# A change to a kernel

A Trainium2 kernel in Tile for eight cores. Each change is traced through the code before it is run; then its result is given, and at the end why.

## The inputs

From the reference program:

~~~python
kernel_name = 'mk_adj_resnorm_d1_adj_512_f7b6cd'
_drawn_inputs = setup_float32
def setup_float32(seed: int = 0):
    np.random.seed(seed)
    _w = jnp.asarray
    def _rec_inputs():
        import jax
        import jax.numpy as jnp
        _gk = jax.random.key(0)
        x = 7.34e-05 + 1 * jax.random.normal(jax.random.fold_in(_gk, 1), (16, 1024, 512), jnp.float32)
        _a = jax.random.bernoulli(jax.random.fold_in(_gk, 2), 0.03125, (1024, 1024))
        _a = jnp.logical_or(_a, jnp.swapaxes(_a, -1, -2))
        _a = jnp.logical_or(_a, jnp.eye(1024, dtype=bool))
        _af = _a.astype(jnp.float32)
        adj = _af
        return x, adj
    x, adj = _rec_inputs()
    def _L0_gnn_setup():
        import jax, jax.numpy as jnp
        import numpy as np
        B, N, D, H = (16, 1025, 512, 8)
        LN_EPS = 1e-05
        def _make_mask(key, n):
            n_proto = n - 1
            adj = jax.random.bernoulli(key, 0.03, (n_proto, n_proto)).astype(jnp.float32)
            adj = jnp.clip(adj + adj.T + jnp.eye(n_proto, dtype=jnp.float32), 0.0, 1.0)
            mask = jnp.zeros((n, n), dtype=jnp.float32)
            mask = mask.at[0, :].set(1.0).at[:, 0].set(1.0)
            mask = mask.at[1:, 1:].set(adj)
            return mask
        key = jax.random.key(0)
        ks = jax.random.split(key, 7)
        s = 1.0 / np.sqrt(D)
        return {'x': jax.random.normal(ks[0], (B, N, D), dtype=jnp.float32), 'w_qkv': jax.random.uniform(ks[1], (D, 3 * D), dtype=jnp.float32, minval=-s, maxval=s), 'w_proj': jax.random.uniform(ks[2], (D, D), dtype=jnp.float32, minval=-s, maxval=s), 'b_proj': jnp.zeros((D,), dtype=jnp.float32), 'ln_gamma': jnp.ones((D,), dtype=jnp.float32), 'ln_beta': jnp.zeros((D,), dtype=jnp.float32), 'attn_mask': _make_mask(ks[3], N)}
    _L0_gnn_all = _L0_gnn_setup()
    _L0_gnn_in = {k: v for k, v in _L0_gnn_all.items() if k in ('w_qkv', 'w_proj', 'b_proj', 'ln_gamma', 'ln_beta', )}
    del _L0_gnn_all
    return {
        "x": x,
        "adj": adj,
        "L0_gnn_w_qkv": _L0_gnn_in["w_qkv"],
        "L0_gnn_w_proj": _L0_gnn_in["w_proj"],
        "L0_gnn_b_proj": _L0_gnn_in["b_proj"],
        "L0_gnn_ln_gamma": _L0_gnn_in["ln_gamma"],
        "L0_gnn_ln_beta": _L0_gnn_in["ln_beta"],
    }
def setup_float32(seed=0):
    import zlib
    import numpy as np
    out = dict(_drawn_inputs(seed))
    spreads = {'L0_gnn_b_proj': (0.0, 0.1), 'L0_gnn_ln_gamma': (1.0, 0.2), 'L0_gnn_ln_beta': (0.0, 0.1)}
    factors = {}
    for name, (base, spread) in spreads.items():
        noise = np.random.default_rng([zlib.crc32(name.encode()), seed]).standard_normal(out[name].shape)
        drawn = base * np.exp(spread * noise) if base else spread * noise
        out[name] = jnp.asarray(drawn.astype(out[name].dtype))
    for name, factor in factors.items():
        out[name] = (out[name] * factor).astype(out[name].dtype)
    return out
def setup_inputs():
    return {k: jnp.asarray(v).astype(jnp.bfloat16) for k, v in setup_float32(0).items()}
~~~

## The kernel

This version passes the check below. Parts that the changes do not touch are left out, as marked.

~~~python
import concourse.bass as bass
import concourse.tile as tile
from concourse import mybir
from concourse.libnrt import ArmIdentity
from concourse.kernels.custom_comms.mesh import tile_mesh_allgather_device
from concourse.kernels.custom_comms.operand import get_peer_info
BF = mybir.dt.bfloat16
F32 = mybir.dt.float32
ALU = mybir.AluOpType
ACTF = mybir.ActivationFunctionType
D = 512
N = 1024
H = 8
HD = 64
NT = 8
KT = 4
# ... lines 17 to 21 left out
def kernel(tc, ins, outs):
    nc = tc.nc
    x, adj = ins["x"], ins["adj"]
    wqkv, wproj = ins["L0_gnn_w_qkv"], ins["L0_gnn_w_proj"]
    bproj, gam, bet = ins["L0_gnn_b_proj"], ins["L0_gnn_ln_gamma"], ins["L0_gnn_ln_beta"]
    out = outs[0]
    import contextlib
    with contextlib.ExitStack() as st:
        const = st.enter_context(tc.tile_pool(name="const", bufs=1))
        ptp = st.enter_context(tc.tile_pool(name="ptp", bufs=3))
        work = st.enter_context(tc.tile_pool(name="work", bufs=3))
        small = st.enter_context(tc.tile_pool(name="small", bufs=8))
# ... lines 34 to 41 stand in the diff
        adjb = const.tile([128, N], BF, name="adjb")
        adjbT = const.tile([128, NT * 128], BF, name="adjbT")
        adjT = const.tile([128, 8, NT * 128], BF, name="adjT")
        ident = const.tile([128, 128], BF, name="ident")
        gb = const.tile([128, D], BF, name="gb")
        bb = const.tile([128, D], BF, name="bb")
        be = const.tile([128, D], BF, name="be")
        xr = x[:, :, :].rearrange("b (t p) d -> b p t d", p=128)
        wr = wqkv[:, :].rearrange("(k p) c -> p k c", p=128)
        warm = const.tile([128, 512], BF, name="warm")
        nc.vector.memset(warm[:], 0.0)
        nc.sync.dma_start(out=xs[:, 0, 0:2, :], in_=xr[0, :, 0:2, :])
        nc.scalar.dma_start(out=wq[:, :, 0:2 * D], in_=wr[:, :, 0:2 * D])
        nc.sync.dma_start(out=xs[:, 0, 2:4, :], in_=xr[0, :, 2:4, :])
        nc.sync.dma_start(out=xs[:, 0, 4:8, :], in_=xr[0, :, 4:8, :])
        nc.sync.dma_start(out=adjb[:], in_=adj[:, :])
        nc.sync.dma_start(out=wq[:, :, 2 * D:], in_=wr[:, :, 2 * D:])
        def late_loads():
            nc.scalar.dma_start(out=xs[:, 1, 0:4, :], in_=xr[1, :, 0:4, :])
            nc.scalar.dma_start(out=xs[:, 1, 4:8, :], in_=xr[1, :, 4:8, :])
            nc.scalar.dma_start(out=wp[:], in_=wproj[:, :].rearrange("(k p) c -> p k c", p=128))
            nc.scalar.dma_start(out=gb[:], in_=gam[:].partition_broadcast(128))
            nc.scalar.dma_start(out=bb[:], in_=bproj[:].partition_broadcast(128))
            nc.scalar.dma_start(out=be[:], in_=bet[:].partition_broadcast(128))
        nc.gpsimd.memset(ident[:], 0.0)
        nc.gpsimd.affine_select(
            out=ident[:], in_=ident[:], pattern=[[-1, 128]], compare_op=ALU.not_equal,
# ... lines 69 to 71 left out
        QT = [[None] * 4, [None] * 4]
        KTt = [[None] * 4, [None] * 4]
# ... lines 74 to 78 left out
        wpc = const.tile([128, KT, D], BF, name="wpc")
        bbc = const.tile([128, D], BF, name="bbc")
        def center_proj():
            s = small.tile([128, KT + 1], F32, name="csum")
            for k in range(KT):
                nc.vector.tensor_reduce(out=s[:, k:k + 1], in_=wp[:, k, :], axis=mybir.AxisListType.X, op=ALU.add)
            nc.vector.tensor_reduce(out=s[:, KT:KT + 1], in_=bb[:], axis=mybir.AxisListType.X, op=ALU.add)
            m = small.tile([128, KT + 1], F32, name="cmean")
            nc.vector.tensor_scalar(out=m[:], in0=s[:], scalar1=-1.0 / D, scalar2=None, op0=ALU.mult)
            for k in range(KT):
                nc.vector.tensor_scalar(out=wpc[:, k, :], in0=wp[:, k, :], scalar1=m[:, k:k + 1], scalar2=None, op0=ALU.add)
            nc.vector.tensor_scalar(out=bbc[:], in0=bb[:], scalar1=m[:, KT:KT + 1], scalar2=None, op0=ALU.add)
        def xpose_x(b, t):
            if t == 0:
                xT[b] = const.tile([128, KT, N], BF, name="xT", tag="xT", bufs=2)
            ps = ps_m.tile([128, KT, 128], BF, name="pxT", tag="m")
            for k in range(KT):
                nc.tensor.transpose(ps[:, k, :], xs[:, b, t, k * 128:(k + 1) * 128], ident[:])
            nc.vector.tensor_copy(xT[b][:, :, t * 128:(t + 1) * 128], ps[:])
        def xpose_adj():
            ps = ps_m.tile([128, NT, 128], BF, name="paT", tag="m")
            for jt in range(NT):
                nc.tensor.transpose(ps[:, jt, :], adjb[:, jt * 128:(jt + 1) * 128], ident[:])
            nc.vector.tensor_scalar(out=adjbT[:], in0=ps[:].rearrange("p a b -> p (a b)"), scalar1=0.0, scalar2=None,
                                    op0=ALU.not_equal)
        ss = const.tile([128, 2, NT], F32, name="ss")
        bound = const.tile([128, 2], F32, name="bound")
        damp = const.tile([128, 2], F32, name="damp")
        quart = const.tile([1, 1], F32, name="quart")
        lam = const.tile([1, 1], F32, name="lam")
        onesr = const.tile([1, 128], BF, name="onesr")
        nc.gpsimd.memset(quart[:], 0.25)
        nc.gpsimd.memset(onesr[:], 1.0)
# ... lines 112 to 119 stand in the diff
        def gram():
            G = ps_s.tile([128, 2, 512], F32, name="pG", tag="S")
            Gv = G[0:64].rearrange("p a (h e) -> p a h e", e=64)
            for w in range(2):
                for h in range(H):
                    c0 = w * D + h * 64
                    for k in range(KT):
# ... lines 127 to 133 stand in the diff
            Av = A[0:64].rearrange("p a (h e) -> p a h e", e=64)
            for w in range(2):
# ... lines 136 to 142 stand in the diff
            for h in range(H):
                nc.tensor.matmul(A2[0:64, h, :], a_[:, 1, h, :], a_[:, 0, h, :], start=True, stop=True)
            r = small.tile([64, H], F32, name="gr", bufs=1)
            nc.vector.tensor_reduce(out=r[:], in_=A2[0:64], axis=mybir.AxisListType.X, op=ALU.add,
                                    apply_absolute_value=True)
            r1 = small.tile([64, 1], BF, name="gr1", bufs=1)
            nc.vector.tensor_reduce(out=r1[:], in_=r[:], axis=mybir.AxisListType.X, op=ALU.max)
            GS["r"] = r1
        def gram4():
            l4 = ps_m.tile([1, 64], F32, name="pl4", tag="m")
            nc.tensor.matmul(l4[:], GS["r"][:], ident[0:64, 0:64], start=True, stop=True)
            l1 = small.tile([1, 1], F32, name="gl1", bufs=1)
            nc.vector.tensor_reduce(out=l1[:], in_=l4[:], axis=mybir.AxisListType.X, op=ALU.max)
            nc.gpsimd.tensor_tensor(out=lam[:], in0=l1[:], in1=quart[:], op=ALU.pow)
        def shift1(b):
            m = small.tile([128, 1], BF, name="xm", bufs=1)
            nc.vector.tensor_reduce(out=m[:], in_=ss[:, b, :], axis=mybir.AxisListType.X, op=ALU.max)
            px = ps_m.tile([1, 128], F32, name="pxm", tag="m")
            nc.tensor.matmul(px[:], m[:], ident[:], start=True, stop=True)
            x2 = small.tile([1, 1], F32, name="x2", bufs=1)
            nc.vector.tensor_reduce(out=x2[:], in_=px[:], axis=mybir.AxisListType.X, op=ALU.max)
            GS["x", b] = small.tile([1, 1], BF, name="xl", bufs=1)
            nc.vector.tensor_tensor(out=GS["x", b][:], in0=x2[:], in1=lam[:], op=ALU.mult)
        def shift2(b):
            pc = ps_m.tile([128, 1], F32, name="pc", tag="m")
            nc.tensor.matmul(pc[:], onesr[:], GS["x", b][:], start=True, stop=True)
            nc.vector.tensor_scalar(out=bound[:, b:b + 1], in0=pc[:], scalar1=0.125 * SLACK, scalar2=SAFE,
                                    op0=ALU.mult, op1=ALU.max)
            r = small.tile([128, 1], F32, name="rb", bufs=1)
            nc.vector.reciprocal(r[:], bound[:, b:b + 1])
            nc.vector.tensor_scalar(out=damp[:, b:b + 1], in0=r[:], scalar1=SAFE, scalar2=1.0, op0=ALU.mult, op1=ALU.min)
        def proj_qk(b, hp, which, half, damped=True):
            ps = ps_m.tile([128, 512], F32, name="pqk", tag="m")
            c0 = which * D + hp * 128
            for k in range(KT):
                nc.tensor.matmul(ps[:], wq[:, k, c0:c0 + 128], xT[b][:, k, half * 512:(half + 1) * 512],
                                 start=(k == 0), stop=(k == KT - 1))
            L = (QT if which == 0 else KTt)[b]
            if L[hp] is None:
                L[hp] = const.tile([128, N], BF, name=f"QK{which}_{hp}", tag=f"QK{which}_{hp}")
            dst = L[hp]
            if which == 0 and damped:
                nc.scalar.mul(dst[:, half * 512:(half + 1) * 512], ps[:], damp[:, b:b + 1])
            else:
                nc.scalar.copy(dst[:, half * 512:(half + 1) * 512], ps[:])
        def proj_v(b, t):
            ps = ps_m.tile([128, 512], F32, name="pv", tag="m")
            for k in range(KT):
# ... lines 191 to 244 stand in the diff
            nc.gpsimd.tensor_tensor(out=o[:], in0=ve[:], in1=mhalf[:], op=ALU.pow)
        def finish_T(o_t):
            pT = ps_m.tile([128, KT, 128], BF, name="pOT", tag="m")
            for k in range(KT):
                nc.tensor.transpose(pT[:, k, :], o_t[:, k * 128:(k + 1) * 128], ident[:])
            oT = work.tile([128, KT, 128], BF, name="oT", tag="oT")
            nc.vector.tensor_copy(oT[:], pT[:])
            return oT
        def finish(oT, x_t):
            ps = ps_m.tile([128, D], F32, name="pO", tag="m")
            for k in range(KT):
                nc.tensor.matmul(ps[:], oT[:, k, :], wpc[:, k, :], start=(k == 0), stop=(k == KT - 1))
            oc = work.tile([128, D], BF, name="oc", tag="oc", bufs=4)
            nc.vector.tensor_tensor(out=oc[:], in0=ps[:], in1=bbc[:], op=ALU.add)
            sq = work.tile([128, D], BF, name="sq", tag="sq")
            var = small.tile([128, 1], F32, name="var")
            nc.scalar.activation(sq[:], oc[:], ACTF.Square, scale=float(D) ** -0.5, accum_out=var[:])
            xb = work.tile([128, D], BF, name="xb", tag="xb", bufs=4)
            nc.gpsimd.tensor_tensor(out=xb[:], in0=x_t, in1=be[:], op=ALU.add)
            return dict(oc=oc, var=var, xb=xb)
        def ln1(L):
            L["rstd"] = small.tile([128, 1], F32, name="rstd")
            rsqrt(L["rstd"], L["var"][:])
        def ln2(L):
            oc, xb = L["oc"], L["xb"]
            w = work.tile([128, D], BF, name="w", tag="w")
            nc.vector.tensor_scalar(out=w[:], in0=gb[:], scalar1=L["rstd"][:], scalar2=1.0, op0=ALU.mult, op1=ALU.add)
            nc.vector.tensor_tensor(out=w[:], in0=oc[:], in1=w[:], op=ALU.mult)
            nc.vector.tensor_tensor(out=xb[:], in0=w[:], in1=xb[:], op=ALU.add)
            stt = small.tile([128, 6], F32, name="stt")
            nc.vector.bn_stats(out=stt[:], in_=xb[:])
            mv = small.tile([128, 2], F32, name="mv")
            nc.vector.bn_aggr(out=mv[:], in_=stt[:])
            L["mv"] = mv
            L["rs2"] = small.tile([128, 1], F32, name="rs2")
            rsqrt(L["rs2"], mv[:, 1:2])
        def ln3(L, out_t):
            nc.vector.tensor_scalar(out=out_t, in0=L["xb"][:], scalar1=L["mv"][:, 0:1], scalar2=L["rs2"][:],
                                    op0=ALU.subtract, op1=ALU.mult)
        def finish_all(oT, x_t, out_t):
            L = finish(oT, x_t)
            ln1(L)
# ... lines 287 to 307 stand in the diff
        def check_rows():
            m = small.tile([1, 1], F32, name="bmax", bufs=1)
            nc.vector.tensor_reduce(out=m[:], in_=bound[0:1, :], axis=mybir.AxisListType.X, op=ALU.max)
            nc.vector.tensor_scalar(out=okmine[:], in0=m[:].broadcast_to([1, 8]), scalar1=1.0, scalar2=None, op0=ALU.mult)
        def decide():
            m = small.tile([1, 1], F32, name="mall", bufs=1)
            nc.vector.tensor_reduce(out=m[:], in_=okgath[:], axis=mybir.AxisListType.XY, op=ALU.max)
            nc.vector.tensor_scalar(out=badi[:], in0=m[:], scalar1=SAFE, scalar2=None, op0=ALU.is_gt)
        mineb = nc.dram_tensor("slow_mine", [2, N, D], BF, kind="Internal")
        everyb = nc.dram_tensor("slow_every", [8, 2, N, D], BF, kind="Internal")
        def slow_path():
            sm = ptp.tile([128, N], F32, name="sm", tag="PT")
            bias = ptp.tile([128, N], F32, name="bias", tag="PT")
            sc = ptp.tile([128, 3, N], BF, name="sc", tag="PT")
            p, msk = sc[:, 0], sc[:, 1]
            pT = sc[:, 2].rearrange("p (a b) -> p a b", a=NT)
            o = work.tile([128, D], BF, name="Oslow", tag="Osb", bufs=2)
            ot = work.tile([128, D], BF, name="outslow", tag="outc", bufs=2)
            for b in range(2):
                QT[b] = [None] * 4
                KTt[b] = [None] * 4
                for t in range(NT):
                    xpose_x(b, t)
                for hp in range(4):
                    for half in range(2):
                        proj_qk(b, hp, 0, half, False)
                        proj_qk(b, hp, 1, half)
                with tc.For_i(0, NT, 1) as r0_:
                    i0 = r0_ * 128
# ... lines 337 to 346 left out
                    for h in range(H):
                        hp, r0 = h // 2, (h % 2) * 64
                        pS = ps_s.tile([128, 2, 512], F32, name="pSs", tag="S")
                        for half in range(2):
                            nc.tensor.matmul(pS[:, half, :], qrow[r0:r0 + 64, hp, :],
                                             KTt[b][hp][r0:r0 + 64, half * 512:(half + 1) * 512], start=True, stop=True)
                        nc.vector.tensor_tensor(out=sm[:], in0=pS[:].rearrange("p a b -> p (a b)"), in1=bias[:], op=ALU.add)
                        mx = small.tile([128, 1], F32, name="mx")
                        nc.vector.tensor_reduce(out=mx[:], in_=sm[:], axis=mybir.AxisListType.X, op=ALU.max)
                        nb = small.tile([128, 1], F32, name="nb")
                        nc.vector.tensor_scalar(out=nb[:], in0=mx[:], scalar1=-0.125, scalar2=None, op0=ALU.mult)
                        nc.scalar.activation(p, sm[:], ACTF.Exp, scale=0.125, bias=nb[:])
                        nc.vector.tensor_tensor(out=p, in0=p, in1=msk, op=ALU.mult)
                        pp = ps_m.tile([128, NT, 128], BF, name="pp", tag="m")
                        for jt in range(NT):
                            nc.tensor.transpose(pp[:, jt, :], sc[:, 0, jt * 128:(jt + 1) * 128], ident[:])
                        nc.vector.tensor_copy(pT, pp[:])
                        pa = ps_av.tile([128, HD + 1], F32, name="pas", tag="av")
                        for jt in range(NT):
                            nc.tensor.matmul(pa[:], sc[:, 2, jt * 128:(jt + 1) * 128], V[b][:, jt, h, :],
                                             start=(jt == 0), stop=(jt == NT - 1))
                        rr = small.tile([128, 1], F32, name="rr")
                        nc.vector.reciprocal(rr[:], pa[:, HD:HD + 1])
                        nc.vector.tensor_scalar(out=o[:, h * 64:(h + 1) * 64], in0=pa[:, 0:HD], scalar1=rr[:],
                                                scalar2=None, op0=ALU.mult)
                    xrow = work.tile([128, D], BF, name="xrow", tag="xrow", bufs=1)
                    nc.sync.dma_start(out=xrow[:], in_=x[b, bass.ds(i0, 128), :])
                    finish_all(finish_T(o), xrow[:], ot[:])
# ... lines 375 to 400 stand in the diff
                                      routing_id=pi.peer_routing_id, dma_engine_mask=pi.peer_dma_mask)
            import heapq
            bg = []
            cnt = [0]
            def add(dl, cost, f, *a, est=0):
                heapq.heappush(bg, (dl, cnt[0], cost, f, a, est))
                cnt[0] += 1
            def pop(s):
                for i, t in enumerate(sorted(bg)):
                    if t[5] <= s:
# ... lines 411 to 413 left out
                        return t[2]
                return None
            LAG = 5
            ET = mybir.EngineType
            with tc.manual_schedule(engines={ET.PE, ET.DVE, ET.Activation, ET.Pool}):
                pw = ps_av.tile([128, 512], F32, name="pw", tag="av")
                for i in range(9):
                    nc.tensor.matmul(pw[:], warm[:, 0:128], warm[:], start=(i == 0), stop=(i == 8))
                xpose_x(0, 0)
                xpose_x(0, 1)
# ... lines 424 to 452 stand in the diff
                        e_ = s0 - 11 if b else 0
                        if not (b == 0 and hp == 0):
                            add(s0 - 1, 1.05, proj_qk, b, hp, 1, 0, est=e_)
                            add(s0 - 1, 1.05, proj_qk, b, hp, 0, 0, est=e_)
                            add(s0 + 1, 1.05, proj_qk, b, hp, 1, 1, est=e_)
                        add(s0 + 15, 1.05, proj_qk, b, hp, 0, 1, est=e_)
                timed = {}
                def at(s, cost, f, *a):
                    timed.setdefault(s, []).append((cost, f, a))
                def gather_flag():
                    check_rows()
# ... lines 464 to 470 stand in the diff
                at(18, 0.1, shift1, 1)
                at(19, 0.1, shift2, 1)
# ... lines 473 to 510 stand in the diff
                    credit = min(credit + 1.0, 1.0)
                    while bg and credit > 0:
                        r_ = pop(s)
                        if r_ is None:
# ... lines 515 to 531 stand in the diff
~~~

## The check

Each version is built for the chip and then run in the instruction-level simulator with its race detector on. The run must end, and the outputs must be finite and agree with the reference within bounds. A version can fail by a data race, a semaphore race, a deadlock, NaN or inf, wrong values, a read of memory that it has not written, or a refusal by the build. The simulator fills memory that was never written with NaN and refuses most reads of bytes that still belong to an earlier tile. Tile gives a tile its slot at its first write; tiles of one tag take their slots in the order in which the code first writes them, while other ready work may be reordered; a deadlock over slots is found when the kernel is built.

## Change 1, to the kernel above

~~~diff
--- before.py
+++ after.py
@@ -34,8 +34,9 @@
         ps_s = st.enter_context(tc.tile_pool(name="ps_s", bufs=2, space=bass.MemoryType.PSUM))
         ps_av = st.enter_context(tc.tile_pool(name="ps_av", bufs=1, space=bass.MemoryType.PSUM))
         ps_m = st.enter_context(tc.tile_pool(name="ps_m", bufs=2, space=bass.MemoryType.PSUM))
-        PIECES = [(0, 0, 0, 4), (0, 1, 0, 4), (1, 0, 0, 4)] + [(1, 1, it, 1) for it in range(4)]
-        recv = [nc.dram_tensor(f"recv{q}", [8, 128, n, D], BF, kind="Internal") for q, (_, _, _, n) in enumerate(PIECES)]
+        CHUNKS = [(0, 0, 4), (0, 4, 4), (1, 0, 4), (1, 4, 2), (1, 6, 2)]
+        PIECES = [(0, 0, 4), (1, 0, 4), (2, 0, 4), (3, 0, 2), (4, 0, 1), (4, 1, 1)]
+        recv = [nc.dram_tensor(f"recv{q}", [8, 128, n, D], BF, kind="Internal") for q, (_, _, n) in enumerate(PIECES)]
         xs = const.tile([128, 2, NT, D], BF, name="xs")
         wq = const.tile([128, KT, 3 * D], BF, name="wq")
         wp = const.tile([128, KT, D], BF, name="wp")
@@ -112,8 +113,8 @@
         GS = {}
         def x_norm_v(b, t):
             sq = work.tile([128, D], BF, name="sqx", tag="sq")
-            nc.vector.tensor_tensor(out=sq[:], in0=xs[:, b, t, :], in1=xs[:, b, t, :], op=ALU.mult)
-            nc.vector.tensor_reduce(out=ss[:, b, t:t + 1], in_=sq[:], axis=mybir.AxisListType.X, op=ALU.add)
+            nc.vector.scalar_tensor_tensor(out=sq[:], in0=xs[:, b, t, :], scalar=1.0, in1=xs[:, b, t, :],
+                                           op0=ALU.mult, op1=ALU.mult, accum_out=ss[:, b, t:t + 1])
         def x_norm(b, t):
             sq = work.tile([128, D], BF, name="sqx", tag="sq")
             nc.scalar.activation(sq[:], xs[:, b, t, :], ACTF.Square, accum_out=ss[:, b, t:t + 1])
@@ -127,7 +128,8 @@
                         nc.tensor.matmul(Gv[:, w, h, :], wq[:, k, c0:c0 + 64], wq[:, k, c0:c0 + 64],
                                          start=(k == 0), stop=(k == KT - 1))
             GS["g"] = const.tile([64, 2, H, 64], BF, name="Gs")
-            nc.vector.tensor_copy(GS["g"][:], Gv)
+            nc.vector.tensor_copy(GS["g"][:, 0], Gv[:, 0])
+            nc.scalar.copy(GS["g"][:, 1], Gv[:, 1])
         def gram2():
             g = GS["g"]
             A = ps_s.tile([128, 2, 512], F32, name="pA", tag="S")
@@ -136,7 +138,8 @@
                 for h in range(H):
                     nc.tensor.matmul(Av[:, w, h, :], g[:, w, h, :], g[:, 1 - w, h, :], start=True, stop=True)
             GS["a"] = const.tile([64, 2, H, 64], BF, name="As")
-            nc.vector.tensor_copy(GS["a"][:], Av)
+            nc.vector.tensor_copy(GS["a"][:, 0], Av[:, 0])
+            nc.scalar.copy(GS["a"][:, 1], Av[:, 1])
         def gram3():
             a_ = GS["a"]
             A2 = ps_m.tile([128, H, 64], F32, name="pA2", tag="m")
@@ -191,54 +194,77 @@
                 nc.tensor.matmul(ps[:], xT[b][:, k, t * 128:(t + 1) * 128], wq[:, k, 2 * D:3 * D],
                                  start=(k == 0), stop=(k == KT - 1))
             nc.vector.tensor_copy(V[b][:, t, :, 0:HD], ps[:].rearrange("p (h d) -> p h d", h=H))
-        units = [(b, c, hp) for b in range(2) for c in range(2) for hp in range(4)]
+        units = [(ch, hp) for ch in range(len(CHUNKS)) for hp in range(4)]
+        LASTU = len(units) - 1
+        steps = []
+        for u, (ch, hp) in enumerate(units):
+            n = CHUNKS[ch][2]
+            for g in range(n):
+                steps.append((u, g, n))
         PT = {}
         AV = {}
         OS = {}
         OUTC = {}
+        def geom(u):
+            ch, hp = units[u]
+            b, t0, n = CHUNKS[ch]
+            return ch, b, hp, t0, n, 128 * n
         def s_group(u, g):
-            b, c, hp = units[u]
+            ch, b, hp, t0, n, w = geom(u)
             if g == 0:
-                PT[u] = ptp.tile([128, NT, 2, 512], BF, name="PT", tag="PT")
+                PT[u] = ptp.tile([128, NT, 2, w], BF, name="PT", tag="PT")
             pt = PT[u]
+            per = 512 // w
             pss = []
-            for jt in (2 * g, 2 * g + 1):
+            for i in range(2):
+                j0 = (2 * g + i) * per
                 ps = ps_s.tile([128, 2, 512], F32, name="pS", tag="S")
-                for hh in range(2):
-                    nc.tensor.matmul(
-                        ps[:, hh, :], KTt[b][hp][hh * 64:(hh + 1) * 64, jt * 128:(jt + 1) * 128],
-                        QT[b][hp][hh * 64:(hh + 1) * 64, c * 512:(c + 1) * 512], start=True, stop=True)
-                pss.append(ps)
-            for i, jt in enumerate((2 * g, 2 * g + 1)):
-                nc.scalar.activation(pt[:, jt], pss[i][:], ACTF.Exp, scale=0.125)
+                pv = ps[:].rearrange("p h (a q) -> p h a q", q=w)
+                for a in range(per):
+                    jt = j0 + a
+                    for hh in range(2):
+                        nc.tensor.matmul(
+                            pv[:, hh, a, :], KTt[b][hp][hh * 64:(hh + 1) * 64, jt * 128:(jt + 1) * 128],
+                            QT[b][hp][hh * 64:(hh + 1) * 64, t0 * 128:t0 * 128 + w], start=True, stop=True)
+                pss.append((j0, pv))
+            for j0, pv in pss:
+                if per == 1:
+                    nc.scalar.activation(pt[:, j0], pv[:, :, 0, :], ACTF.Exp, scale=0.125)
+                else:
+                    nc.scalar.activation(pt[:, j0:j0 + per].rearrange("p a h q -> p h a q"), pv, ACTF.Exp, scale=0.125)
         def mask_group(u, g):
-            b, c, hp = units[u]
-            for i, jt in enumerate((2 * g, 2 * g + 1)):
-                eng = nc.gpsimd if (g < 3 and i == 1 and u < 15) else nc.vector
-                mk = adjT[:, c * 4:c * 4 + 4, jt * 128:(jt + 1) * 128].unsqueeze(1).broadcast_to([128, 2, 4, 128])
-                pv = PT[u][:, jt].rearrange("p h (r i) -> p h r i", i=128)
-                eng.tensor_tensor(out=pv, in0=pv, in1=mk, op=ALU.mult)
+            ch, b, hp, t0, n, w = geom(u)
+            per = 512 // w
+            for i in range(2):
+                on_pool = i == 1 and u < LASTU - 1 and (g < 3 if n == 4 else g == 0)
+                eng = nc.gpsimd if on_pool else nc.vector
+                for a in range(per):
+                    jt = (2 * g + i) * per + a
+                    mk = adjT[:, t0:t0 + n, jt * 128:(jt + 1) * 128].unsqueeze(1).broadcast_to([128, 2, n, 128])
+                    pv = PT[u][:, jt].rearrange("p h (r i) -> p h r i", i=128)
+                    eng.tensor_tensor(out=pv, in0=pv, in1=mk, op=ALU.mult)
         def av_group(u, g):
-            b, c, hp = units[u]
+            ch, b, hp, t0, n, w = geom(u)
+            per = 512 // w
             if g == 0:
                 pav = ps_av.tile([128, 2, 512], F32, name="pAV", tag="av")
-                AV[u] = pav[:, :, 0:4 * (HD + 1)].rearrange("p h (i d) -> p h i d", d=HD + 1)
-            for jt in (2 * g, 2 * g + 1):
+                AV[u] = pav[:, :, 0:n * (HD + 1)].rearrange("p h (i d) -> p h i d", d=HD + 1)
+            for jt in range(2 * g * per, 2 * (g + 1) * per):
                 for hh in range(2):
-                    for it in range(4):
+                    for it in range(n):
                         nc.tensor.matmul(
                             AV[u][:, hh, it, :], PT[u][:, jt, hh, it * 128:(it + 1) * 128],
                             V[b][:, jt, hp * 2 + hh, :], start=(jt == 0 and it == 0), stop=(jt == NT - 1),
                             skip_group_check=True)
-            if g == 3:
+            if g == n - 1:
                 if hp == 0:
-                    OS[(b, c)] = work.tile([128, 4, D], BF, name="Osb", tag="Osb", bufs=2)
-                o = OS[(b, c)]
-                r = small.tile([128, 2, 4], F32, name="rz")
+                    OS[ch] = work.tile([128, n, D], BF, name="Osb", tag="Osb", bufs=2)
+                o = OS[ch]
+                r = small.tile([128, 2, n], F32, name="rz")
                 nc.vector.reciprocal(r[:], AV[u][:, :, :, HD])
                 ov = o[:, :, hp * 128:(hp + 1) * 128].rearrange("p i (h d) -> p h i d", h=2)
-                nc.vector.tensor_tensor(out=ov, in0=AV[u][:, :, :, 0:HD], in1=r[:].unsqueeze(3).broadcast_to([128, 2, 4, HD]),
-                                        op=ALU.mult)
+                nc.vector.tensor_tensor(out=ov, in0=AV[u][:, :, :, 0:HD],
+                                        in1=r[:].unsqueeze(3).broadcast_to([128, 2, n, HD]), op=ALU.mult)
         def rsqrt(o, v):
             ve = small.tile([128, 1], F32, name="ve")
             nc.vector.tensor_scalar(out=ve[:], in0=v, scalar1=EPS, scalar2=None, op0=ALU.add)
@@ -287,21 +313,75 @@
             ln2(L)
             ln3(L, out_t)
         OT = {}
-        def out_T(b, c, it):
-            OT[b, c, it] = finish_T(OS[(b, c)][:, it, :])
+        def out_T(ch, it):
+            OT[ch, it] = finish_T(OS[ch][:, it, :])
         LN = {}
-        def out_proj(b, c, it):
-            LN[b, c, it] = finish(OT[b, c, it], xs[:, b, c * 4 + it, :])
-        def out_ln(ph, b, c, it):
-            L = LN[b, c, it]
+        def out_proj(ch, it):
+            b, t0, n = CHUNKS[ch]
+            LN[ch, it] = finish(OT[ch, it], xs[:, b, t0 + it, :])
+        def outc(ch, it):
+            if it == 0:
+                OUTC[ch] = work.tile([128, CHUNKS[ch][2], D], BF, name="outc", tag="outc", bufs=2)
+            return OUTC[ch][:, it, :]
+        def out_ln(ph, ch, it):
+            L = LN[ch, it]
             if ph == 1:
                 ln1(L)
             elif ph == 2:
                 ln2(L)
             else:
-                if it == 0:
-                    OUTC[(b, c)] = work.tile([128, 4, D], BF, name="outc", tag="outc", bufs=2)
-                ln3(L, OUTC[(b, c)][:, it, :])
+                ln3(L, outc(ch, it))
+        def tail(ch):
+            b, t0, n = CHUNKS[ch]
+            Ls = []
+            pTs, oTs, pOs = [], [], []
+            for it in range(n):
+                xb = work.tile([128, D], BF, name="xb", tag="xb", bufs=4)
+                nc.gpsimd.tensor_tensor(out=xb[:], in0=xs[:, b, t0 + it, :], in1=be[:], op=ALU.add)
+                Ls.append(dict(xb=xb))
+            for it in range(n):
+                pT = ps_m.tile([128, KT, 128], BF, name="pOT", tag="m")
+                for k in range(KT):
+                    nc.tensor.transpose(pT[:, k, :], OS[ch][:, it, k * 128:(k + 1) * 128], ident[:])
+                pTs.append(pT)
+            for it in range(n):
+                oT = work.tile([128, KT, 128], BF, name="oT", tag="oT")
+                if it % 2 == 0:
+                    nc.vector.tensor_copy(oT[:], pTs[it][:])
+                else:
+                    nc.scalar.copy(oT[:], pTs[it][:])
+                oTs.append(oT)
+            for it in range(n):
+                ps = ps_s.tile([128, 2, 512], F32, name="pOl", tag="S")[:, 0, :]
+                nc.tensor.matmul(ps, onesr[:], bbc[0:1, :], start=True, stop=False)
+                for k in range(KT):
+                    nc.tensor.matmul(ps, oTs[it][:, k, :], wpc[:, k, :], start=False, stop=(k == KT - 1))
+                pOs.append(ps)
+            for it in range(n):
+                sq = work.tile([128, D], BF, name="sq", tag="sq")
+                Ls[it]["var"] = small.tile([128, 1], F32, name="var")
+                nc.scalar.activation(sq[:], pOs[it], ACTF.Square, scale=float(D) ** -0.5, accum_out=Ls[it]["var"][:])
+            for it in range(n):
+                ln1(Ls[it])
+            ws = []
+            for it in range(n):
+                w = work.tile([128, D], BF, name="w", tag="w")
+                nc.vector.tensor_scalar(out=w[:], in0=gb[:], scalar1=Ls[it]["rstd"][:], scalar2=1.0, op0=ALU.mult, op1=ALU.add)
+                ws.append(w)
+            for it in range(n):
+                w, xb = ws[it], Ls[it]["xb"]
+                nc.vector.tensor_tensor(out=w[:], in0=pOs[it], in1=w[:], op=ALU.mult)
+                nc.vector.tensor_tensor(out=xb[:], in0=w[:], in1=xb[:], op=ALU.add)
+                stt = small.tile([128, 6], F32, name="stt")
+                nc.vector.bn_stats(out=stt[:], in_=xb[:])
+                mv = small.tile([128, 2], F32, name="mv")
+                nc.vector.bn_aggr(out=mv[:], in_=stt[:])
+                Ls[it]["mv"] = mv
+                Ls[it]["rs2"] = small.tile([128, 1], F32, name="rs2")
+                rsqrt(Ls[it]["rs2"], mv[:, 1:2])
+                if it > 0:
+                    ln3(Ls[it - 1], outc(ch, it - 1))
+            ln3(Ls[n - 1], outc(ch, n - 1))
         okgath = const.tile([1, 8, 8], F32, name="okgath")
         okmine = const.tile([1, 8], F32, name="okmine")
         badi = const.tile([1, 1], mybir.dt.int32, name="badi")
@@ -375,26 +455,28 @@
                     nc.sync.dma_start(out=mineb[b, bass.ds(i0, 128), :], in_=ot[:])
             tile_mesh_allgather_device(tc, everyb[:], mineb[:], replica_groups=[list(range(8))])
             nc.sync.dma_start(out=out[:, :, :].rearrange("(r b) n d -> r b n d", r=8), in_=everyb[:])
-        outr = out[:, :, :].rearrange("(r b) (c t p) d -> b c r p t d", r=8, c=2, p=128)
-        outq = out[:, :, :].rearrange("(r b) (c t p) d -> b c t r p d", r=8, c=2, p=128)
+        outr = out[:, :, :].rearrange("(r b) (t p) d -> b t r p d", r=8, p=128)
+        outp = out[:, :, :].rearrange("(r b) (t p) d -> b r p t d", r=8, p=128)
         NP_ = len(PIECES)
         with tc.collective(replica_groups=[list(range(8))], shared_outs=[r[:] for r in recv] + [okgath[:], adjT[:]], sems=NP_ + 2) as cc:
             def send(q):
-                b, c, i0, n = PIECES[q]
+                ch, i0, n = PIECES[q]
+                b, t0, _ = CHUNKS[ch]
+                t0 += i0
                 for arm in tc.SwitchCoreId([mybir.EngineType.Pool, mybir.EngineType.SP], n=128):
                     rank = arm.logical % 8
                     chip = [ArmIdentity(k, n=128) for k in range(int(arm) // 8 * 8, int(arm) // 8 * 8 + 8)]
                     pas = {a.logical % 8: a.pa for a in chip}
-                    src = OUTC[(b, c)][:, i0:i0 + n, :]
+                    src = OUTC[ch][:, i0:i0 + n, :]
                     if rank == 0:
                         inc = sum(bin(get_peer_info(pas[r], arm.pa).peer_dma_mask).count("1") for r in range(1, 8))
-                        nc.sync.dma_start(out=outr[b, c, 0][:, i0:i0 + n, :], in_=src)
+                        nc.sync.dma_start(out=outp[b, 0][:, t0:t0 + n, :], in_=src)
                         cc.wait_inc(cc.sems[q], inc, acquire=[recv[q][:]])
                         if n > 1:
                             for r in range(1, 8):
-                                nc.sync.dma_start(out=outr[b, c, r][:, i0:i0 + n, :], in_=recv[q][r])
+                                nc.sync.dma_start(out=outp[b, r][:, t0:t0 + n, :], in_=recv[q][r])
                         else:
-                            nc.sync.dma_start(out=outq[b, c, i0, 1:8], in_=recv[q][1:8, :, 0, :])
+                            nc.sync.dma_start(out=outr[b, t0, 1:8], in_=recv[q][1:8, :, 0, :])
                     else:
                         pi = get_peer_info(arm.pa, pas[0])
                         cc.remote_dma(recv[q][rank], src, remote_sem=cc.sems[q], pid=pi.peer_pid,
@@ -424,29 +506,32 @@
                 x_norm(0, 0)
                 x_norm(0, 1)
                 gram()
-                for t in range(2, 4):
-                    xpose_x(0, t)
-                    x_norm(0, t)
+                xpose_x(0, 2)
+                xpose_x(0, 3)
+                x_norm(0, 2)
+                proj_qk(0, 0, 1, 0)
                 gram2()
-                for t in range(4, 8):
-                    xpose_x(0, t)
-                    if t < 6:
-                        x_norm(0, t)
-                    if t == 5:
-                        gram3()
-                    if t == 6:
-                        gram4()
+                x_norm_v(0, 3)
+                xpose_x(0, 4)
+                xpose_x(0, 5)
+                x_norm(0, 4)
+                x_norm(0, 5)
+                gram3()
+                xpose_x(0, 6)
+                gram4()
                 x_norm_v(0, 6)
-                x_norm_v(0, 7)
-                late_loads()
+                xpose_x(0, 7)
+                x_norm(0, 7)
+                shift1(0)
+                proj_qk(0, 0, 1, 1)
                 xpose_adj()
                 cc.remote_dma_broadcast_einops(adjT[:], adjbT[:], remote_sem=cc.sems[NP_ + 1], repeat="R p f -> S p R f")
                 cc.wait_inc(cc.sems[NP_ + 1], 16, acquire=[adjT[:]])
-                shift1(0)
-                proj_qk(0, 0, 1, 0)
                 shift2(0)
                 proj_qk(0, 0, 0, 0)
-                proj_qk(0, 0, 1, 1)
+                late_loads()
+                proj_v(0, 0)
+                proj_v(0, 1)
                 for b in range(2):
                     for hp in range(4):
                         s0 = b * 32 + hp * 4
@@ -464,7 +549,8 @@
                     cc.remote_dma_broadcast_einops(okgath[:], okmine[:], remote_sem=cc.sems[NP_], repeat="R p f -> S p R f")
                     cc.wait_inc(cc.sems[NP_], 16, acquire=[okgath[:]])
                 for t in range(8):
-                    add(LAG + t // 2 - 1, 1.05, proj_v, 0, t)
+                    if t > 1:
+                        add(LAG + t // 2 - 1, 1.05, proj_v, 0, t)
                     at(8 + t, 0.3, xpose_x, 1, t)
                     at(8 + t, 0.0, x_norm, 1, t)
                     add(18 + 2 * t, 1.05, proj_v, 1, t, est=10)
@@ -473,38 +559,49 @@
                 at(22, 0.0, gather_flag)
                 at(56, 0.0, decide)
                 at(12, 0.0, center_proj)
-                nstep = 64
+                nstep = len(steps)
                 av_at = {}
                 w_ = 0
                 for s in range(nstep + LAG):
-                    n = 1 if s >= LAG else 0
-                    if s >= 58 and s - w_ > 3:
-                        n = 2
-                    for _ in range(n):
-                        if w_ < nstep:
-                            av_at.setdefault(s, []).append(w_)
-                            w_ += 1
+                    lag = LAG if s < 48 else (3 if s < 61 else 2)
+                    n = 0
+                    while w_ <= s - lag and w_ < nstep and n < 2:
+                        av_at.setdefault(s, []).append(w_)
+                        w_ += 1
+                        n += 1
                 credit = 0.0
-                for s in range(nstep + LAG):
+                for s in range(nstep + 2):
                     while bg and bg[0][0] <= s and bg[0][5] <= s:
                         credit -= pop(s)
                     if s < nstep:
-                        s_group(s // 4, s % 4)
+                        s_group(*steps[s][:2])
                     if 0 < s <= nstep:
-                        mask_group((s - 1) // 4, (s - 1) % 4)
+                        mask_group(*steps[s - 1][:2])
                     for w_ in av_at.get(s, []):
-                        u, g = w_ // 4, w_ % 4
+                        u, g, n = steps[w_]
                         av_group(u, g)
-                        b, c, hp = units[u]
-                        if g == 3 and hp == 3 and u < 15:
-                            for it in range(4):
-                                t0 = s + 2 + 2 * it
-                                at(t0, 0.3, out_T, b, c, it)
-                                at(t0 + 2, 1.05, out_proj, b, c, it)
-                                at(t0 + 3, 0.0, out_ln, 1, b, c, it)
-                                at(t0 + 5, 0.0, out_ln, 2, b, c, it)
-                                at(t0 + 7, 0.0, out_ln, 3, b, c, it)
-                            at(s + 16, 0.0, send, b * 2 + c)
+                        ch, hp = units[u]
+                        if g == n - 1 and hp == 3:
+                            if ch < 2:
+                                for it in range(4):
+                                    t0 = s + 2 + 2 * it
+                                    for d, cost, f, a_ in ((0, 0.3, out_T, ()), (2, 1.05, out_proj, ()), (3, 0, out_ln, (1,)),
+                                                           (5, 0, out_ln, (2,)), (7, 0, out_ln, (3,))):
+                                        at(t0 + d, cost, f, *a_, ch, it)
+                                at(s + 16, 0.0, send, ch)
+                            elif ch == 2:
+                                for it in range(4):
+                                    t0 = s + 1 + it
+                                    for d, cost, f, a_ in ((0, 0.3, out_T, ()), (1, 1.05, out_proj, ()), (2, 0, out_ln, (1,)),
+                                                           (3, 0, out_ln, (2,)), (4, 0, out_ln, (3,))):
+                                        at(t0 + d, cost, f, *a_, ch, it)
+                                at(s + 10, 0.0, send, ch)
+                            elif ch == 3:
+                                for d, cost, f, a_ in ((1, 0.3, out_T, ()), (2, 1.05, out_proj, ()), (3, 0, out_ln, (1,)),
+                                                       (4, 0, out_ln, (2,)), (5, 0, out_ln, (3,))):
+                                    for it in range(2):
+                                        at(s + d, cost, f, *a_, ch, it)
+                                at(s + 6, 0.0, send, ch)
                     for cost, f, a_ in timed.pop(s, []):
                         f(*a_)
                         credit -= cost
@@ -515,17 +612,9 @@
                             break
                         credit -= r_
                 assert not bg and not timed, (bg, timed)
-                for it in range(4):
-                    out_T(1, 1, it)
-                    out_proj(1, 1, it)
-                    out_ln(1, 1, 1, it)
-                    if it > 0:
-                        out_ln(2, 1, 1, it - 1)
-                        out_ln(3, 1, 1, it - 1)
-                        send(2 + it)
-                out_ln(2, 1, 1, 3)
-                out_ln(3, 1, 1, 3)
-                send(6)
+                tail(4)
+                send(4)
+                send(5)
         bad = nc.values_load(badi[:], min_val=0, max_val=1, skip_runtime_bounds_check_because="the result of a comparison is 0 or 1")
         with tc.If(bad != 0):
             slow_path()
~~~

### Trace

1. Hunks, in order.
 - PIECES/CHUNKS: five chunks (batch, first row tile, count), six pieces, `recv` shapes.
 - `x_norm_v`: one `scalar_tensor_tensor` with `accum_out` into `ss`.
 - `gram`, `gram2`: evacuation split over Vector and Scalar, tiles `Gs`, `As`.
 - `units`, `steps`, `s_group`, `mask_group`, `av_group`: width `w`, tags PT, S, av, Osb.
 - `out_T` to `tail`: re-keyed by chunk; `tail` uses tags m, S, oT, sq, w, xb, outc.
 - `send`: views `outp`, `outr`, semaphores by piece.
 - Prologue order; two early `proj_v`.
 - Step loop: `av_at` lags, timed jobs, tail calls.

2. Pieces: (3,0,2) covers chunk 3; (4,0,1) and (4,1,1) cover chunk 4. `sems=NP_ + 2` is 8, indices 0..5 for pieces, 6 for the flag, 7 for `adjT`. Piece 5 gives t0 = 6+1 = 7, and `outr[b, t0, 1:8]` has shape [7,128,512], equal to `recv[q][1:8, :, 0, :]`. Shapes agree.

3. `x_norm_v` reads `xs` twice on Vector, both from SBUF and both starting at partition 0, so the different-quadrant case does not arise. `accum_out` fills one column of `ss`. Tiles 0..7 of batch 0 are covered: `x_norm` 0,1,2,4,5,7 and `x_norm_v` 3,6, all before `shift1(0)`. `gram4` writes `lam` before it too. `proj_qk(0,0,1,0)` needs `xT` columns 0..511, and tiles 0..3 are transposed by then; `proj_qk(0,0,1,1)` follows tile 7.

4. Gram evacuation: w=0 is PSUM bank 0 of the pair and w=1 bank 1, so Vector and Scalar read different banks. The collision rule in the Trainium skill's PSUM page is per bank and quadrant, so the split is clear of it.

5. `s_group` with n=2: w=256, per=2, `pv` is [128,2,2,256]. Each hh stays in its own 2 KiB bank. Do row tiles 0 and 64 share a bank? Index `hh` selects both the row tile and the bank, so no. Two `start=True` matmuls in one bank each finish alone; clearing bits does not clear data, as the PSUM page says. For g=0, j0 is 0 and 2; for g=1, 4 and 6; all eight jt are written. The Exp output `p h a q` matches `pv`.

6. `av_group` with n=2: jt runs 0..3 then 4..7. The bank gets `start` only at jt=0, it=0; it=1 finds clear bits and overwrites, then accumulates. Evacuation at g=1. Sound.

7. Step numbers: units 0..11 have four steps each, 0..47. Unit 12 (chunk 3, hp 0) has steps 48, 49; unit 13 (hp 1) 50, 51; unit 14 (hp 2) 52, 53; unit 15 (hp 3) 54, 55; chunk 4 takes 56..63. Length 64. Formerly the second half of batch 1 took 48+4·hp; now it takes 48+2·hp.

8. Who writes Q columns 512..1023 of batch 1? Only `proj_qk(1, hp, 0, 1)`, queued by the unchanged `add(s0 + 15, 1.05, proj_qk, b, hp, 0, 1, est=e_)` with `s0 = b * 32 + hp * 4`. Deadlines: hp0 47, hp1 51, hp2 55, hp3 59. First reads: `s_group` with `t0 * 128:t0 * 128 + w` = 512:768 at steps 48, 50, 52, 54. Only hp0 is forced in time. Question: does spare credit run hp1 before step 50?

9. Credit gains at most 1 a step, `min(credit + 1.0, 1.0)`, so at most 50 through step 49. Queue ahead of the hp1 job by deadline:
 - batch 0 `proj_qk`: 1 + 3·4 = 13;
 - `proj_v` batch 0: 6 (t=2..7); batch 1: 8;
 - batch 1 `proj_qk`: hp0 4, hp1 3 (35,35,37), hp2 3 (39,39,41), hp3 3 (43,43,45).
 That is 40 jobs, 42.0 credits. Timed costs by step 49: transposes 8·0.3 = 2.4, shifts 0.2, chunk 0 output 4·1.35 = 5.4 (av of w=15 at s=20, jobs 22..30), chunk 1 output 5.4 (av of w=31 at s=36, jobs 38..46). Sum 13.4. Total 55.4 against 50: credit is at most -5.4 at the end of step 49, so the loop `while bg and credit > 0` does not run.

10. Could it pop earlier, while later jobs are still ineligible? Its `est` is 36-11 = 25. At steps 25..28 hp2 and hp3 are ineligible (est 29, 33), leaving 34 jobs ahead, 35.7 credits against at most 29. At 29..32, 37 jobs, 38.85 against 33. At 33..40 all 40, 42 against 41 at most. At 41, 42 plus at least 2.6 timed exceeds 42, and the outputs of chunks 0 and 1 keep it short afterwards. No step gives positive credit. Lines of `pop` are left out, but its printed frame takes sorted order with `t[5] <= s`.

11. Step 50 by hand: forced pops require `bg[0][0] <= s`; the head is the hp1 job with 51, so nothing pops. Then `s_group(13, 0)` issues matmuls reading `QT[1][1][..., 512:768]`. `QT[1][1]` exists: its half 0 was forced by 35, which made the new tile with tag `QK0_1` in a `bufs=1` pool. That tile took the slot of batch 0's `QT[0][1]`; columns 512..1023 have had no write under the new tile. The write comes at step 51, later in code, so tracking would order it after the read rather than before. hp2 (due 55, read 52) and hp3 (due 59, read 54) depend on the same spare credit and, with -5.4, are late as well.

12. Remaining places. `tail`: two `pOT` in two m slots, two `pOl` in two S slots, each matmul group contained in its own tile. The seed matmul uses `onesr` [1,128] and `bbc[0:1]`, both BF16 on partition 0; it starts the bank and the rest accumulate. `outc` bufs 2: chunk 4 takes chunk 2's slot after its send at step 60. Timed jobs end at 64 (chunk 3 av at 58, +6), inside range 66. The av of step 63 falls at s=65, after its mask at 64.

13. Ranking: the step-50 read of unwritten Q columns is fixed by code order and so holds on every schedule. The bytes there belong to the earlier batch 0 tile, which the simulator refuses. No earlier fault was found. The forecast is a read of data that the new tile never wrote.

Verdict before the run: it reads memory that it has not written, or goes out of bounds (chance of passing: 4 in 100).

### Result

The version read memory that it had not written, or went out of bounds.

~~~text
concourse.bass_interp.WorkerFailure: Worker process crashed during simulation: 1 (exit code 1), 2 (exit code 1), 3 (exit code 1), 4 (exit code 1), 5 (exit code 1), 6 (exit code 1), 7 (exit code 1), 8 (exit code 1)
Worker 1 raised RuntimeError: Attempt to read data for sbuf tensor QK0_1_1715 (id: 143) accessed memory that's potentially conflicting with
- QK0_1_437 (line 185, id: 53)
(The other workers' errors are in this exception's `raised`, and on stderr.)
~~~

## Trying a fix

Steps 8 to 11 of the trace found it: tensor QK0_1_1715 is `QT[1][1]`, read at step 50 before its second half is written, and QK0_1_437 is batch 0's tile in the same slot. The deadlines must follow the new reads, 48 + 2·hp.

~~~diff
--- before.py
+++ after.py
@@ -541,5 +541,5 @@
                             add(s0 - 1, 1.05, proj_qk, b, hp, 0, 0, est=e_)
                             add(s0 + 1, 1.05, proj_qk, b, hp, 1, 1, est=e_)
-                        add(s0 + 15, 1.05, proj_qk, b, hp, 0, 1, est=e_)
+                        add(s0 + 15 - 2 * hp * b, 1.05, proj_qk, b, hp, 0, 1, est=e_)
                 timed = {}
                 def at(s, cost, f, *a):
~~~

Batch 1 deadlines become 47, 49, 51 and 53, each one step before its first read; batch 0 keeps 15, 19, 23 and 27 against reads at 16 to 28. The earliest permitted steps stay 21 to 33, so batch 0's tiles are finished with. Slots of PT, Osb, outc and xb recount cleanly. The remaining risk is a fault in `tail` or the late sends that the first fault hid. Chance of passing: 88 in 100.

The patched version passed the check.

The run confirms that deadlines 47, 49, 51 and 53 clear the refused read, and that nothing behind it fails the check; the patched version was not run on a chip. The patch cures the fault: the writes themselves now come before their reads. It gives up deadline slack of two, four and six steps for head pairs 1, 2 and 3, and no part of the change. Its one line was tested as a whole.

## Why change 1 failed

The rule, stated by the checker's description, is that most reads of bytes still owned by an earlier tile are refused, this one included. Before the change each batch 1 write was due one step before its first read, at 48, 52, 56 and 60; two steps per unit in chunk 3 removed that margin for head pairs 1 to 3. A chip would be harmed (not run): by the code, some of batch 1's scores in chunk 3 would use batch 0's queries.

The trace in hindsight. The forecast was right. Step 8 decided it by setting the deadlines against the new reads; steps 9 and 10 showed that spare credit does not save head pair 1. Recounted: 13 + 6 + 8 + 13 = 40 jobs, 42.0 credits, with 13.4 timed makes 55.4 against 50.

Steps 9 and 10 lean on `pop`, part of which is left out, as step 10 says. The result settles that doubt for head pair 1, whose tile is the one refused, while head pair 0 passed. The late writes of head pairs 2 and 3 were not reached by the failing run; the patched version has moved them as well.

To carry over. When a change shortens the steps per unit in a software schedule, recompute each producer's deadline against the new first read of its data, especially a half-tile write into a single-slot tag whose other half already created the tile.
